# A change to a kernel

A Trainium2 kernel in raw Bass. Each change is traced through the code before it is run; then its result is given, and at the end why.

## The inputs

From the reference program:

~~~python
kernel_name = 'mk_gnn_ffn_d4_gnn_r16_923d71'
~~~

The reference program's inputs, by name, type and shape:

~~~text
x: float32 [625, 512]
src: int32 [10000]
dst: int32 [10000]
edge_attr_128: float32 [10000, 128]
node_vec1: float32 [625, 1]
L0_gnn_eps: float32 []
L0_gnn_W1: float32 [512, 1024]
L0_gnn_b1: float32 [1024]
L0_gnn_g1: float32 [1024]
L0_gnn_be1: float32 [1024]
L0_gnn_W2: float32 [1024, 512]
L0_gnn_b2: float32 [512]
L0_gnn_g2: float32 [512]
L0_gnn_be2: float32 [512]
L0_ffn_router_w: float32 [512, 8]
L0_ffn_w1: float32 [8, 512, 128]
L0_ffn_b1: float32 [8, 128]
L0_ffn_w2: float32 [8, 128, 512]
L0_ffn_b2: float32 [8, 512]
L0_ffn_gamma: float32 [8, 512]
L0_ffn_beta: float32 [8, 512]
L1_gnn_We: float32 [3, 128, 512]
L1_gnn_be: float32 [3, 512]
L1_gnn_eps: float32 [3]
L1_gnn_W1: float32 [3, 512, 512]
L1_gnn_b1: float32 [3, 512]
L1_gnn_W2: float32 [3, 512, 512]
L1_gnn_b2: float32 [3, 512]
L1_gnn_gamma: float32 [3, 512]
L1_gnn_beta: float32 [3, 512]
L1_gnn_Wf: float32 [512, 512]
L1_gnn_bf: float32 [512]
L1_ffn_w_gating: float32 [512, 6]
L1_ffn_gamma: float32 [512]
L1_ffn_w1: float32 [6, 512, 128]
L1_ffn_w2: float32 [6, 128, 512]
L2_gnn_f_w1: float32 [64, 16]
L2_gnn_f_b1: float32 [16]
L2_gnn_f_w2: float32 [16, 16]
L2_gnn_f_b2: float32 [16]
L2_gnn_s1_w: float32 [4, 16, 512]
L2_gnn_s1_b: float32 [4, 512]
L2_gnn_b1_w: float32 [4, 16, 512]
L2_gnn_b1_b: float32 [4, 512]
L2_gnn_wq: float32 [4, 512, 512]
L2_gnn_bq: float32 [4, 512]
L2_gnn_wk: float32 [4, 512, 512]
L2_gnn_bk: float32 [4, 512]
L2_gnn_wv: float32 [4, 512, 512]
L2_gnn_bv: float32 [4, 512]
L2_gnn_wo: float32 [4, 512, 512]
L2_gnn_bo: float32 [4, 512]
L2_gnn_s2_w: float32 [4, 16, 512]
L2_gnn_s2_b: float32 [4, 512]
L2_gnn_b2_w: float32 [4, 16, 512]
L2_gnn_b2_b: float32 [4, 512]
L2_gnn_m_w1: float32 [4, 512, 512]
L2_gnn_m_b1: float32 [4, 512]
L2_gnn_m_w2: float32 [4, 512, 512]
L2_gnn_m_b2: float32 [4, 512]
L2_ffn_router_w: float32 [64, 512]
L2_ffn_bias_corr: float32 [64]
L2_ffn_Wg: float32 [64, 512, 160]
L2_ffn_Wu: float32 [64, 512, 160]
L2_ffn_Wd: float32 [64, 160, 512]
L2_ffn_sWg: float32 [512, 512]
L2_ffn_sWu: float32 [512, 512]
L2_ffn_sWd: float32 [512, 512]
L3_gnn_W1: float32 [512, 512]
L3_gnn_b1: float32 [512]
L3_gnn_W2: float32 [512, 512]
L3_gnn_b2: float32 [512]
L3_ffn_gate_w: float32 [512, 8]
L3_ffn_gate_b: float32 [8]
L3_ffn_w1: float32 [8, 512, 1024]
L3_ffn_b1: float32 [8, 1024]
L3_ffn_w2: float32 [8, 1024, 512]
L3_ffn_b2: float32 [8, 512]
~~~

## The kernel

This version passes the check below. Parts that the changes do not touch are left out, as marked.

~~~python
import concourse.bass as bass
from concourse import mybir
from contextlib import ExitStack
F32 = mybir.dt.float32
BF16 = mybir.dt.bfloat16
I32 = mybir.dt.int32
U32 = mybir.dt.uint32
ALU = mybir.AluOpType
ACT = mybir.ActivationFunctionType
AX = mybir.AxisListType
N, E, D = 625, 10000, 512
R = 125
T = N // R
PARTS = ((0, 112), (112, R))
EC = E // R
HF = 313
NP = 2 * HF
KD = D // 128
NSLOT = 84
# ... lines 20 to 27 left out
    def mark(self, ins):
        ins.then_inc(self.sem, 1)
        self.n += 1
    def wait(self):
        self.engine.wait_ge(self.sem, self.n)
    def link(self, ins):
        self.mark(ins)
        self.wait()
class Ring:
    def __init__(self, readers, sems, slots):
        self.readers, self.sems, self.slots = readers, sems, slots
    def slot(self, j):
        return j % self.slots
    def wait_read(self, engine, j):
        who = self.readers[j]
        engine.wait_ge(self.sems[who], self.readers[:j + 1].count(who))
    def acquire(self, pe, j):
        if j >= self.slots:
            self.wait_read(pe, j - self.slots)
# ... lines 47 to 50 left out
def matmul_rows(nc, out, lhs, rhs, nk):
    for k in range(nk):
        last = nc.tensor.matmul(out, lhs(k), rhs(k), start=(k == 0), stop=(k == nk - 1))
    return last
def matmul_columns(nc, slot, m, lhs, rhs, nk):
    for k in range(nk):
        for a in range(2):
            last = nc.tensor.matmul(slot[0:m, a, 0:HF], lhs(k), rhs(k)[:, a * HF:(a + 1) * HF],
                                    start=(k == 0), stop=(k == nk - 1))
    return last
# ... lines 61 to 68 left out
def layer_norm_dve(nc, dve, b, chain, s, src, dst, eps_col=0, pre=None):
    for t in range(T):
        chain.mark(nc.vector.bn_stats(b.stats[0:R, t, :], src[:, t, :]))
    chain.wait()
    for t in range(T):
        chain.mark(nc.vector.bn_aggr(b.mv[0:R, t, :], b.stats[0:R, t, :]))
    chain.wait()
    nc.vector.tensor_copy(b.var[0:R, 0:T], b.mv[0:R, :, 1]).then_inc(s["stats_ready"], 1)
    dve.wait_ge(s["std_ready"], 1)
    chain.link(nc.vector.reciprocal(b.rstd[0:R, 0:T], b.std[0:R, 0:T]))
    for t in range(T):
        nc.vector.tensor_scalar(dst[:, t, :], src[:, t, :], b.mv[0:R, t, 0:1], b.rstd[0:R, t:t + 1],
                                ALU.subtract, ALU.mult).then_inc(s["xn_ready"], 1)
def layer_norm_act(nc, act, b, s, eps):
    act.wait_ge(s["stats_ready"], 1)
    nc.scalar.activation(b.std[0:R, 0:T], b.var[0:R, 0:T], ACT.Sqrt, bias=eps).then_inc(s["std_ready"], 1)
def transposes_pe(nc, pe, b, s, src, ready, banks=(6, 7), identity=None):
    for t in range(T):
        if ready is not None:
            pe.wait_ge(ready, t + 1)
        if t >= 2:
            pe.wait_ge(s["xt_ready"], t - 1)
        for k in range(KD):
            last = nc.tensor.transpose(b.ps[:, banks[t % 2], k * R:(k + 1) * R],
                                       src[:, t, k * 128:(k + 1) * 128], b.ident[0:R, 0:R])
        last.then_inc(s["transposed"], 1)
def transposes_act(nc, act, b, s, dst, banks=(6, 7)):
    for t in range(T):
        act.wait_ge(s["transposed"], t + 1)
        nc.scalar.activation(dst[:, :, t * R:(t + 1) * R],
                             b.ps[:, banks[t % 2], 0:KD * R].rearrange("p (k n) -> p k n", k=KD),
                             ACT.Copy).then_inc(s["xt_ready"], 1)
def semaphores(p, tag, *names):
    ctx = ExitStack()
    by_name = {n: ctx.enter_context(p.nc.semaphore(f"{tag}_{n}")) for n in names}
    p.open.append((ctx, by_name))
    return by_name
# ... lines 106 to 132 left out
def edges_block(nc, p, b, A):
    s = semaphores(p, "edge", "idx_in", "x_in", "cols_in", "iota_set", "ones_set", "constants", "pool_done", "chain",
# ... lines 135 to 141 left out
    KR, RG, RR, LG = 6, 4, 3, 4
# ... lines 143 to 161 left out
    with nc.Block(no_gpsimd_drain=True) as block:
        @block.sync
        def _(sp):
# ... lines 165 to 167 left out
            sp.dma_start(b.cols[:, :], A["cols"]).then_inc(s["cols_in"], 16)
# ... lines 169 to 178 left out
        def _(pool):
# ... lines 180 to 186 left out
            nc.gpsimd.memset(b.eps5[:, :], 1e-5).then_inc(s["pool_done"], 1)
            nc.gpsimd.memset(b.ident[:, :], 0.0).then_inc(s["ones_set"], 1)
# ... lines 189 to 193 left out
            nc.gpsimd.memset(b.XT[:, :, :], 0.0).then_inc(s["pool_done"], 1)
            nc.gpsimd.memset(b.GT[:, :], 0.0).then_inc(s["pool_done"], 1)
            nc.gpsimd.memset(b.CNT[:, :, N:NP], 0.0).then_inc(s["pool_done"], 1)
# ... lines 197 to 243 left out
        def _(dve):
# ... lines 245 to 340 left out
            v.tensor_copy(b.var[0:R, 0:T], b.mv[0:R, :, 1]).then_inc(s["stats_ready"], 1)
            i0, i1, i2, i3 = (b.slot_int[:, i, :] for i in range(4))
            f0, f1, f2 = (b.slot_float[:, i, :] for i in range(3))
# ... lines 344 to 355 left out
            v.tensor_copy(i3, f0).then_inc(s["unpacked"], 1)
# ... lines 357 to 362 left out
            for t in range(NSLOT):
# ... lines 364 to 367 left out
                if t == 1:
                    dve.wait_ge(s["std_ready"], 1)
                    c.link(v.reciprocal(b.rstd[0:R, 0:T], b.std[0:R, 0:T]))
                if 2 <= t < 2 + T:
                    k = t - 2
                    v.tensor_scalar(b.XN[0:R, k, :], b.X[0:R, k, :], b.mv[0:R, k, 0:1], b.rstd[0:R, k:k + 1],
                                    ALU.subtract, ALU.mult).then_inc(s["xn_ready"], 1)
# ... lines 375 to 379 left out
        def _(act):
            act.wait_ge(s["pool_done"], 1)
            act.wait_ge(s["stats_ready"], 1)
            nc.scalar.activation(b.std[0:R, 0:T], b.var[0:R, 0:T], ACT.Sqrt, bias=b.eps5[0:R, :])\
                .then_inc(s["std_ready"], 1)
            def distances(g):
                if g >= 2:
                    act.wait_ge(s["row_hot"], g - 1)
                for a in range(RG):
                    nc.scalar.activation(near[g % 2][:, a, :], b.iota[:, 0:R], ACT.Abs,
                                         bias=b.slot_near[:, RG * g + a:RG * g + a + 1]).then_inc(s["near"], 1)
            act.wait_ge(s["unpacked"], 1)
            distances(0)
            for g in range(groups):
# ... lines 394 to 398 left out
                nc.scalar.activation(row_hot[g % RR], near[g % 2], ACT.Relu, scale=-1.0, bias=1.0)\
# ... lines 400 to 402 left out
            for k in (0, 1):
                nc.scalar.activation(*counts_of(k), ACT.Copy).then_inc(s["cnt_act"], 1)
EARLY, LATE = 28, 16
def l0_gnn_block(nc, p, b, A):
    s = semaphores(p, "g0", "chain", "cnt_ready",
             "mm", "act", "dve", "bn_var", "bn_std", "bn_affine", "bn_done", "sum_ready", "out_t")
    ring = Ring(["act"] * 16, {"act": s["act"]}, 4)
    H1, H2 = 2 * D // 128, D // 128
    W1 = b.W[:, 0:4096].rearrange("p (k n) -> p k n", k=KD)
    W2 = b.W[:, 4096:8192].rearrange("p (k n) -> p k n", k=H1)
    C = b.col_of
    with nc.Block(no_gpsimd_drain=True) as block:
        @block.sync
        def _(sp):
            gamma = b.KT[:, :, :].rearrange("p k n -> p (k n)")[:, 0:2048]
            sp.dma_start(gamma, A["L0_ffn_gamma"][2048:4096].partition_broadcast(128)).then_inc(p.f0_gamma, 16)
            sp.wait_ge(s["mm"], H2 + H1)
            sp.dma_start(b.W[:, 0:4096], A["L0_ffn_w1"]).then_inc(p.f0_w1, 16)
            sp.wait_ge(s["mm"], H2 + H1 + H2)
            sp.dma_start(b.W[:, 4096:8192], A["L0_ffn_w2"]).then_inc(p.f0_w2, 16)
        @block.gpsimd
        def _(pool):
            slot = EARLY
            for m in range(H2 + H1 + H2):
                pool.wait_ge(s["mm"], m + 1)
                if m == H2:
                    for t in range(T):
                        nc.gpsimd.tensor_tensor(b.H[0:R, t, :], b.X[0:R, t, :], b.XN[0:R, t, :], ALU.add)\
                            .then_inc(s["sum_ready"], 1)
                n = 2 if m < H2 + H1 else 4
                gather_attributes(nc, pool, p, b, A, range(slot, slot + n))
                slot += n
        @block.vector
        def _(dve):
            c = Chain(dve, s["chain"])
            v = nc.vector
            c.mark(v.tensor_scalar(b.eps_col[0:R, :], b.eps_col[0:R, :], 1.0, None, ALU.add))
            for t in range(T):
# ... lines 441 to 459 stand in the diff
            c.mark(v.tensor_tensor(b.pick_f32[0:96, :], b.ident[0:96, 0:8], b.ident[0:96, 32:40], ALU.add))
            c.link(v.tensor_copy(rounded, b2))
            c.link(v.tensor_tensor(rest, b2, rounded, ALU.subtract))
            c.mark(v.tensor_tensor(b.pick[0:96, :], b.pick_f32[0:96, :], b.ident[0:96, 64:72], ALU.add))
            c.mark(v.tensor_copy(b.pieces[0:32, :], rounded[0:32, :]))
            c.mark(v.tensor_copy(b.pieces[32:64, :], rest[32:64, :]))
# ... lines 466 to 514 stand in the diff
                act.wait_ge(s["mm"], m + 1)
                nc.scalar.activation(halves(b.XT[:, m, :]), b.slot(ring.slot(m))[:, :, 0:HF], ACT.Copy)\
                    .then_inc(s["act"], 1)
            for m in range(H1 + H2):
# ... lines 519 to 538 stand in the diff
        c.mark(v.max(b.top_val[0:R, t, :], logits[:, t, :]))
    c.wait()
    for t in range(T):
        c.mark(v.max_index(b.top_idx[0:R, t, :], b.top_val[0:R, t, :], logits[:, t, :]))
    c.wait()
    c.mark(v.tensor_tensor(b.gate_tmp[0:R, :, 0:8], logits, b.top_val[0:R, :, 0:1].to_broadcast([R, T, 8]),
                           ALU.subtract))
# ... lines 546 to 558 left out
    c.link(v.reciprocal(b.few[0:R, 2, 0:T], b.few[0:R, 1, 0:T]))
    v.tensor_tensor(out, b.gate_tmp[0:R, :, 0:8], b.few[0:R, 2, 0:T].unsqueeze(2).to_broadcast([R, T, 8]),
                    ALU.mult).then_inc(s["gates_ready"], 1)
def experts_top2_act(nc, act, b, s):
    act.wait_ge(s["logits_shifted"], 1)
# ... lines 564 to 574 stand in the diff
    half = [x[:, :, :].rearrange("p k n -> p (k n)")[:, 0:2048] for x in (b.QT, b.KT)]
    gamma = [h[:, 512 * e:512 * (e + 1)] for h in half for e in range(4)]
    S = [b.H[0:R, :, :], b.V[0:R, :, :], b.P[0:R, :, 0:D]]
    C = b.col_of["f0b1"]
    with nc.Block(no_gpsimd_drain=True) as block:
# ... lines 580 to 583 left out
            sp.wait_ge(s["added"], TD * NE)
            for u in range(GATHER_RING):
                sp.wait_ge(p.attr_in[u], 16 * len(range(u, NSLOT, GATHER_RING)))
            sp.wait_ge(s["added_pool"], TP * NE)
        @block.vector
# ... lines 589 to 595 stand in the diff
            dve.wait_ge(s["logits_copied"], 1)
            experts_top2(nc, dve, None, c, b, b.logits[0:R, :, 0:8], b.gates[0:R, :, 0:8], s, 0)
            dve.wait_ge(s["gates_ready"], 1)
            def wait_added(e, t):
                if t < TD:
# ... lines 601 to 603 left out
            def statistics(e):
                sb = S[e % 3]
                for t in range(T):
# ... lines 607 to 610 left out
                    v.tensor_tensor(sb[:, t, :], b.XN[0:R, t, :], b.ps[0:R, 4 + j % 4, :], ALU.add)\
# ... lines 612 to 616 left out
                    c.mark(v.bn_stats(b.stats[0:R, t, :], sb[:, t, :]))
                c.wait()
                for t in range(T):
                    c.mark(v.bn_aggr(b.mv2[0:R, e % 2, t, :], b.stats[0:R, t, :]))
                c.wait()
                v.tensor_copy(b.var[0:R, 0:T], b.mv2[0:R, e % 2, :, 1]).then_inc(s["var_ready"], 1)
            def affine(e):
# ... lines 624 to 627 left out
                c.link(v.reciprocal(sc, b.std[0:R, 0:T]))
# ... lines 629 to 653 left out
        def _(pool):
            pool.wait_ge(p.f0_gamma, 32)
            slot, late = NSLOT - LATE, (3, 3, 2, 2, 2, 2, 2, 0)
            for e in range(NE):
# ... lines 658 to 667 left out
                    nc.gpsimd.tensor_tensor(b.X[0:R, t, :], b.X[0:R, t, :], S[e % 3][:, t, :], ALU.add)\
                        .then_inc(s["added_pool"], 1)
                gather_attributes(nc, pool, p, b, A, range(slot, slot + late[e]))
                slot += late[e]
        @block.tensor
# ... lines 673 to 685 stand in the diff
                                   lambda k: b.router[:, k * 8:(k + 1) * 8], KD)
            last.then_inc(s["logits"], 1)
            hidden(1)
# ... lines 689 to 695 stand in the diff
                        pe.wait_ge(s["y_read"], j - 3)
                    bank = b.ps[0:R, 4 + j % 4, :]
                    nc.tensor.matmul(bank, b.pick[0:96, e:e + 1].to_broadcast([96, R]), b.pieces, start=True, stop=False)
                    nc.tensor.matmul(bank, b.HT[:, e, t * R:(t + 1) * R], W2[:, e, :], start=False, stop=True)\
                        .then_inc(s["y_mm"], 1)
                if e + 2 < NE:
                    hidden(e + 2)
                if e == NE - 2:
                    pe.wait_ge(s["gates_ready"], 1)
                    for t in range(T):
                        last = nc.tensor.transpose(b.ps[0:8, t // 4, (t % 4) * 128:(t % 4) * 128 + R],
                                                   b.gates[0:R, t, 0:8], b.ident[0:R, 0:R])
# ... lines 708 to 710 left out
                if t >= 2:
                    pe.wait_ge(s["beta_added"], t - 1)
                nc.tensor.matmul(b.ps[0:R, 2 + t % 2, :], b.GT[:, t * R:(t + 1) * R], b.RB[:, 0:512],
                                 start=True, stop=True).then_inc(s["beta_mm"], 1)
# ... lines 715 to 726 stand in the diff
                act.wait_ge(s["var_ready"], e + 1)
                if e:
                    act.wait_ge(s["affine"], e)
                nc.scalar.activation(b.std[0:R, 0:T], b.var[0:R, 0:T], ACT.Sqrt, bias=b.eps6[0:R, :])\
                    .then_inc(s["std_e"], 1)
                if e + 2 < NE:
                    hidden_out(e + 2)
                act.wait_ge(s["affine"], e + 1)
                for t in range(T):
                    nc.scalar.activation(S[e % 3][:, t, :], S[e % 3][:, t, :], ACT.Identity,
                                         scale=b.aff[0:R, e % 2, 0, t:t + 1], bias=b.aff[0:R, e % 2, 1, t:t + 1])\
                        .then_inc(s["normed"], 1)
                if e == NE - 2:
                    act.wait_ge(s["gates_t"], 1)
                    gt = b.GT[0:8, 0:4 * R].rearrange("p (t n) -> p t n", t=4)
                    nc.scalar.activation(gt, b.ps[0:8, 0, :].rearrange("p (t n) -> p t n", t=4)[:, :, 0:R], ACT.Copy)\
                        .then_inc(s["gt_ready"], 1)
                    nc.scalar.activation(b.GT[0:8, 4 * R:N], b.ps[0:8, 1, 0:R], ACT.Copy).then_inc(s["gt_ready"], 1)
    close_retired(retired)
FIRST_NORM = ("plus_one", "cond_mm", "y_ready", "var", "std", "xt_mm", "v_mm", "v_out", "c_act")
FIRST_TILES = 3
def l1_gnn_block(nc, p, b, A, hb):
    retired = retire(p)
    s = semaphores(p, "g1", "chain", "transposed", "stored_act", "stored_dve", "we_in", "cols_in", "eps_ready", "zeros_ready",
                   "hb_ready", "hb_stored", "w12_in", "wf_in", "edge_mm", "pre_ready", "relu_ready", "hot_ready", "sum_mm",
                   "closed", "xt_act", "xt_dve", "m1_mm", "hidden", "m2_mm", "b2_added", "relu_done", "var", "std", "h_ready",
                   "next_row", "t_mm", "t_out", "wf_mm", "x_biased", "x_added", "vec_in", "angles", "embedded", "h1_mm", "h1", "cond_mm", "cond",
                   "gate_in", "scale_in", "w1_in", "w2_in", "xvar", "xstd", "hvar", "hstd", "xn_ready", "hn_ready",
# ... lines 755 to 757 left out
    p.g2 = dict(zip(FIRST_NORM, p.sems(*(f"g2_{x}" for x in FIRST_NORM))))
    g2 = p.g2
# ... lines 760 to 762 left out
    NL, GR, HR, PR, G = 3, 12, 8, 3, 4
    arrived = p.sems(*(f"g1_rows_in{u}" for u in range(GR)))
    w0 = NSLOT * 128
    We = [b.XN[:, i, :] for i in range(NL)]
    W1 = b.W[:, w0 + 512:w0 + 2560].rearrange("p (k n) -> p k n", k=KD)
    W2 = b.W[:, w0 + 2560:w0 + 4608].rearrange("p (k n) -> p k n", k=KD)
    Wf = b.W[:, 0:2048].rearrange("p (k n) -> p k n", k=KD)
    NEXT, B2, GAMMA, BETA = (b.RB[:, 512 * i:512 * (i + 1)] for i in range(4))
    GA, GB = (0, 3 * R), (3 * R, N)
    sums = b.ps[:, 3:8, :].rearrange("p t d -> p (t d)")
    edges = [x[:, :, :].rearrange("p k n -> p (k n)")[:, 512 * u:512 * (u + 1)] for x in (b.QT, b.KT, b.XT)
             for u in range(4)]
    pf = b.P[:, :, :].rearrange("p t n -> p (t n)")
# ... lines 776 to 785 left out
    C = b.col_of
# ... lines 787 to 804 left out
    with nc.Block(no_gpsimd_drain=True) as block:
        @block.sync
        def _(sp):
# ... lines 808 to 818 left out
            sp.dma_start(ph[:, 0:N], A["node_vec1"].partition_broadcast(NF)).then_inc(s["vec_in"], 16)
# ... lines 820 to 823 left out
            for layer in range(NL):
                for t in range(T):
                    sp.wait_ge(s["hb_ready"], T * layer + t + 1)
                    for lo, hi in PARTS:
                        sp.dma_start(hb[t * R + lo:t * R + hi, :], b.V[lo:hi, t, :]).then_inc(s["hb_stored"], 16)
# ... lines 829 to 871 left out
        def _(pool):
# ... lines 873 to 892 left out
            nc.gpsimd.memset(b.KT[:, :, N:NP], 0.0).then_inc(s["pad_zero"], 1)
        @block.tensor
        def _(pe):
# ... lines 896 to 903 left out
            def first(layer, m, bank, group, half):
                lo, hi = group
                if half and m >= 2:
                    pe.wait_ge(s["hidden"], 8 * layer + m - 1)
                matmul_rows(nc, b.ps[:, bank, 0:hi - lo], lambda k: W1[:, k, m * 128:(m + 1) * 128],
                            lambda k: b.XT[:, k, lo:hi], KD).then_inc(s["m1_mm"], 1)
            def second(layer, t):
                if t >= 2:
                    pe.wait_ge(s["b2_added"], T * layer + t - 1)
                for k in range(KD):
                    pe.wait_ge(s["hidden"], 8 * layer + (0 if t < 3 else 4) + k + 1)
                    last = nc.tensor.matmul(b.ps[0:R, 6 + t % 2, :], b.HT[:, k, t * R:(t + 1) * R], W2[:, k, :],
                                            start=(k == 0), stop=(k == KD - 1))
                last.then_inc(s["m2_mm"], 1)
# ... lines 918 to 933 left out
            def embed(w, rhs, m, done):
                matmul_columns(nc, b.slot(1), m, lambda k: w, lambda k: rhs, 1).then_inc(s[done], 1)
            def normed_turned(t):
                pe.wait_ge(s["xn_ready"], t + 1)
# ... lines 938 to 951 left out
            def expert_hidden(x, half):
                lo, hi = (GA, GB)[half]
# ... lines 954 to 956 left out
                matmul_rows(nc, b.ps[:, 2 * (x % 2) + half, 0:hi - lo], lambda k: FW1[:, x, k, :],
                            lambda k: b.XT[:, k, lo:hi], KD).then_inc(s["e_mm"], 1)
# ... lines 959 to 967 left out
            def next_condition(t):
                if t == 0:
                    pe.wait_ge(g2["plus_one"], 1)
# ... lines 971 to 978 left out
                last.then_inc(g2["cond_mm"], 1)
            def next_turned(t):
                pe.wait_ge(g2["y_ready"], t + 1)
# ... lines 982 to 984 left out
                last.then_inc(g2["xt_mm"], 1)
            def next_value(t):
                if t == 0:
                    pe.wait_ge(p.g2_qkv, 16)
                pe.wait_ge(g2["c_act"], t + 1)
                matmul_rows(nc, b.ps[0:R, 1 + t, :], lambda k: b.XT[:, k, t * R:(t + 1) * R], lambda k: WV[:, k, :], KD)\
                    .then_inc(g2["v_mm"], 1)
# ... lines 992 to 1104 left out
        def _(act):
            def root(layer, t):
                act.wait_ge(s["var"], 1 + T * layer + t + 1)
                nc.scalar.activation(b.std[0:R, t:t + 1], b.mv[0:R, t, 1:2], ACT.Sqrt, bias=b.eps5[0:R, :])\
                    .then_inc(s["std"], 1)
            def hidden_out(layer, m, bank, group, half):
                lo, hi = group
                act.wait_ge(s["m1_mm"], 8 * layer + 4 * half + m + 1)
                nc.scalar.activation(b.HT[:, m, lo:hi], b.ps[:, bank, 0:hi - lo], ACT.Relu,
                                     bias=b.lcols[:, 4 * layer + m:4 * layer + m + 1]).then_inc(s["hidden"], 1)
            def rectified(layer, t):
                act.wait_ge(s["b2_added"], T * layer + t + 1)
                nc.scalar.activation(b.V[0:R, t, :], b.V[0:R, t, :], ACT.Relu).then_inc(s["relu_done"], 1)
# ... lines 1118 to 1122 left out
            def row_root(var, std, out, mv, t):
                act.wait_ge(s[var], t + 1)
                nc.scalar.activation(out[0:R, t:t + 1], mv[0:R, t, 1:2], ACT.Sqrt, bias=b.eps5[0:R, :])\
                    .then_inc(s[std], 1)
            def next_root(t):
                act.wait_ge(g2["var"], t + 1)
                nc.scalar.activation(b.std[0:R, t:t + 1], b.mv[0:R, t, 1:2], ACT.Sqrt, bias=b.eps5[0:R, :])\
                    .then_inc(g2["std"], 1)
            def next_turned_out(t):
                act.wait_ge(g2["xt_mm"], t + 1)
                nc.scalar.activation(b.XT[:, :, t * R:(t + 1) * R],
                                     b.ps[:, 1 + t, 0:KD * R].rearrange("p (k n) -> p k n", k=KD), ACT.Copy)\
                    .then_inc(g2["c_act"], 1)
# ... lines 1136 to 1150 left out
            def expert_out(x, half):
                lo, hi = (GA, GB)[half]
# ... lines 1153 to 1155 left out
            for g in range(len(groups)):
# ... lines 1157 to 1160 left out
                if g == 5:
                    act.wait_ge(s["var"], 1)
# ... lines 1163 to 1165 left out
            for layer in range(NL):
                for t in range(USED):
                    n = USED * layer + t
                    act.wait_ge(s["pre_ready"], n + 1)
                    nc.scalar.activation(edges[n % GR], edges[n % GR], ACT.Relu).then_inc(s["relu_ready"], 1)
# ... lines 1171 to 1175 left out
                for t in range(0, T, 2):
                    act.wait_ge(s["closed"], T * layer + t + 1)
                    nc.scalar.activation(b.XT[:, :, t * R:(t + 1) * R], tile_sums(t), ACT.Copy).then_inc(s["xt_act"], 1)
# ... lines 1179 to 1185 left out
                if layer == 1:
                    act.wait_ge(s["h1_mm"], 1)
                    nc.scalar.activation(halves(emb_hidden), b.slot(1)[0:16, :, 0:HF], ACT.Silu,
                                         bias=b.cols[0:16, C["f_b1"]:C["f_b1"] + 1]).then_inc(s["h1"], 1)
# ... lines 1190 to 1195 left out
                if layer == 1:
                    act.wait_ge(s["cond_mm"], 1)
                    nc.scalar.activation(halves(b.GT[0:64, :]), b.slot(1)[0:64, :, 0:HF], ACT.Identity,
                                         bias=b.cols[0:64, C["f_b2"]:C["f_b2"] + 1]).then_inc(s["cond"], 1)
# ... lines 1200 to 1228 left out
            for x in range(2, NE):
                for half in range(2):
                    expert_out(x, half)
                if x == 2:
                    act.wait_ge(s["cnt_max"], 1)
                    nc.scalar.activation(b.LOGC[0:R, :, :], b.P[0:R, :, :], ACT.Ln).then_inc(s["log_ready"], 1)
            for n in range(2):
                act.wait_ge(p.g2_affine[n], 32)
                nc.scalar.activation(b.affine[n][0:32, 0:D], b.affine[n][0:32, 0:D], ACT.Identity,
                                     bias=b.ident[0:32, 16:17]).then_inc(g2["plus_one"], 1)
# ... lines 1239 to 1249 left out
        def _(dve):
# ... lines 1251 to 1287 left out
            def stream_added(t):
                dve.wait_ge(s["wf_mm"], t + 1)
                dve.wait_ge(s["x_biased"], t + 1)
                v.tensor_tensor(b.X[0:R, t, :], b.X[0:R, t, :], b.ps[0:R, 4 + t % 2, :], ALU.add).then_inc(s["x_added"], 1)
                dve.wait_ge(s["x_added"], t + 1)
                c.link(v.bn_stats(b.stats[0:R, t, :], b.X[0:R, t, :]))
                v.bn_aggr(b.mv[0:R, t, :], b.stats[0:R, t, :]).then_inc(s["xvar"], 1)
            def stream_normed(t):
                dve.wait_ge(s["xstd"], t + 1)
                c.link(v.reciprocal(b.rstd[0:R, t:t + 1], b.std[0:R, t:t + 1]))
                v.tensor_scalar(b.XN[0:R, t, :], b.X[0:R, t, :], b.mv[0:R, t, 0:1], b.rstd[0:R, t:t + 1], ALU.subtract,
                                ALU.mult).then_inc(s["xn_ready"], 1)
                dve.wait_ge(s["xn_ready"], t + 1)
                c.link(v.bn_stats(b.stats[0:R, t, :], b.XN[0:R, t, :]))
                v.bn_aggr(b.mv2[0:R, 0, t, :], b.stats[0:R, t, :]).then_inc(s["hvar"], 1)
                dve.wait_ge(s["hvar"], t + 1)
                dve.wait_ge(s["t_mm"], t + 1)
                c.mark(v.scalar_tensor_tensor(b.H[0:R, t, :], b.XN[0:R, t, :], b.mv2[0:R, 0, t, 0:1], SCALE[0:R, :],
                                              ALU.subtract, ALU.mult))
# ... lines 1307 to 1387 left out
            v.tensor_copy(b.var[0:R, 0:T], b.mv[0:R, :, 1]).then_inc(s["var"], 1)
# ... lines 1389 to 1488 left out
def l2_gnn_block(nc, p, b, A):
    retired = retire(p)
    p.f2_in, p.f2_weights, p.f2_stored = p.sems("f2_in", "f2_weights_in", "f2_rows_stored")
    s = semaphores(p, "g2", "chain", "k_mm", "q_mm", "qb_mm", "qb_out", "c_dve", "score_mm", "score_read", "shift", "exp",
                   "p_ready", "pt_mm", "pt_out", "ot_mm", "ot_out", "o_mm", "h1_added", "m1_mm", "m2_mm", "h2_added",
                   "bo_added", "mb2_added", "stats")
# ... lines 1495 to 1498 left out
    P = [b.P[0:R, u, :] for u in range(5)]
# ... lines 1500 to 1502 left out
    GA, GB = (0, 3 * R), (3 * R, N)
    scale = 128.0 ** -0.5
# ... lines 1505 to 1511 left out
    def bias(layer, i):
# ... lines 1513 to 1515 left out
    with nc.Block(no_gpsimd_drain=True) as block:
# ... lines 1517 to 1565 left out
        def _(pe):
            def acquire(q, i):
                if i >= 4 and (q or i - 4 >= T1[0]):
                    if ITEMS[i - 4] == "act":
                        pe.wait_ge(s["c_act"], act_done(q, i - 4))
                    else:
                        pe.wait_ge(s["c_dve"], dve_done(q, i - 4))
# ... lines 1573 to 1589 left out
            def columns(q, i, m, w, group, done):
                acquire(q, i)
                lo, hi = group
# ... lines 1593 to 1649 left out
            def second(layer, t):
                if t == 0:
                    pe.wait_ge(s["ot_out"], NJ * (layer + 1))
                elif t == 1:
                    pe.wait_ge(s["h1_added"], T * (layer + 1))
                else:
                    pe.wait_ge(s["h2_added"], T * layer + t - 1)
                for k in range(KD):
                    pe.wait_ge(s["c_act"], act_done(layer + 1, (M1A if t < 3 else M1B) + k))
                    last = nc.tensor.matmul(b.ps[0:R, 4 + t % 2, :], b.HT[:, k, t * R:(t + 1) * R], M2[:, k, :],
                                            start=(k == 0), stop=(k == KD - 1))
                last.then_inc(s["m2_mm"], 1)
# ... lines 1662 to 1733 left out
        def _(act):
            def plus_one(layer, n):
                act.wait_ge(p.g2_affine[n], 32 * (layer + 1))
                nc.scalar.activation(b.affine[n][0:32, 0:D], b.affine[n][0:32, 0:D], ACT.Identity,
                                     bias=b.ident[0:32, 16:17]).then_inc(s["plus_one"], 1)
# ... lines 1739 to 1747 left out
            def key_out(layer, m, i, group, half):
                lo, hi = group
# ... lines 1750 to 1752 left out
            def hidden_out(layer, m, i, group, half):
                lo, hi = group
                act.wait_ge(s["m1_mm"], 8 * layer + 4 * half + m + 1)
                nc.scalar.activation(b.HT[:, m, lo:hi], b.ps[:, i % 4, 0:hi - lo], ACT.Relu, bias=bias(layer, 8 + m))\
                    .then_inc(s["c_act"], 1)
# ... lines 1758 to 1823 left out
        def _(dve):
# ... lines 1825 to 1875 left out
            for layer in range(NL):
# ... lines 1877 to 1885 left out
                for i in range(NJ):
# ... lines 1887 to 1894 left out
                    v.tensor_tensor_reduce(
                        out=halves(P[i % 5]), in0=b.slot(0)[0:R, :, 0:HF], in1=halves(b.LOGC[0:R, t, :]),
                        scale=1.0, scalar=-3e38, op0=ALU.add, op1=ALU.max,
# ... lines 1898 to 1929 left out
def l2_experts_block(nc, p, b, A, r):
    retired = retire(p)
    NE, NG, TG, K, NS = r.ne, 8, 4, r.k, r.ns
# ... lines 1933 to 1952 left out
    in_slot, slot = (table(3008 + 32 * i, T * K) for i in range(2))
# ... lines 1954 to 1966 left out
    with nc.Block(no_gpsimd_drain=True) as block:
# ... lines 1968 to 1994 left out
        def _(pe):
            def unit(j):
                m, lo, hi = units[j]
# ... lines 1998 to 2190 left out
        self.bias = [b.lcols[:, 0:8], b.lcols[:, 8:16]]
# ... lines 2192 to 2201 left out
def l2_routed_blocks(nc, p, b, A, r):
    retired = retire(p)
    HE, HM = 160, 128
    NS, WR, RR, GR, YR, LAG = r.ns, r.WR, r.RR, r.GR, 4, 7
    W1 = b.H[:, :, :].rearrange("p t n -> p (t n)")[:, 0:2048]
    W2 = b.P[:, :, :].rearrange("p t n -> p (t n)")[:, 0:2048]
# ... lines 2208 to 2353 left out
def l3_block(nc, p, b, A, r2, r3):
# ... lines 2355 to 2366 left out
    W1, W2 = (x[:, :, :].rearrange("p t n -> p (t n)")[:, 0:2048].rearrange("p (k n) -> p k n", k=KD)
# ... lines 2368 to 2384 left out
    found, in_slot, slot = (lf[0:R, 3040 + 12 * i:3040 + 12 * i + T * K] for i in range(3))
# ... lines 2386 to 2665 left out
def l3_routed_block(nc, p, b, A, r):
    NS, U, GR, YR, H2 = r.ns, 2, r.GR, 4, 2 * D // 128
# ... lines 2668 to 2670 left out
    W1 = [x.rearrange("p (k n) -> p k n", k=KD) for x in r.w_first]
    W2 = [x.rearrange("p (k n) -> p k n", k=H2) for x in r.w_second]
# ... lines 2673 to 2675 left out
    with nc.Block(no_gpsimd_drain=True) as block:
# ... lines 2677 to 2720 left out
        def _(act):
            for sl in range(NS):
                u = sl % U
                act.wait_ge(w1_in[u], 32 * (sl // U + 1))
                for m in range(H2):
# ... lines 2726 to 2728 left out
                    nc.scalar.activation(hT[u][:, m, :], b.ps[:, 1 + m % 4, 0:128], ACT.Relu,
                                         bias=r.bias[u][:, m:m + 1]).then_inc(s["hidden_ready"], 1)
# ... lines 2731 to 2785 left out
        b.ps = ctx.enter_context(nc.psum_tensor("ps", [128, 8, 512], F32))
        b.slot = lambda j: b.ps[:, 2 * j:2 * j + 2, :]
        b.X = sb("X", [128, T, D])
        b.XN = sb("XN", [128, T, D])
        b.H = sb("H", [128, T, D])
        b.V = sb("V", [128, T, D])
        b.XT = sb("XT", [128, KD, NP])
        b.HT = sb("HT", [128, 8, NP])
        b.QT = sb("QT", [128, KD, NP])
# ... lines 2795 to 2797 left out
        b.P = sb("P", [128, T, NP])
        b.W = sb("W", [128, 16384])
        b.RB = sb("RB", [128, 2048])
        b.ident, b.tri = sb("ident", [128, 128]), sb("tri", [128, 128])
# ... lines 2802 to 2806 left out
        b.cols = sb("cols", [128, sum(n for _, n in _COLS)])
# ... lines 2808 to 2813 left out
        b.eps5, b.eps6, b.half_pi = sb("eps5", [128, 1]), sb("eps6", [128, 1]), sb("half_pi", [128, 1])
        b.eps_col = sb("eps_col", [128, 1])
        b.stats, b.mv, b.mv2 = sb("stats", [128, T, 6]), sb("mv", [128, T, 2]), sb("mv2", [128, 2, T, 2])
        b.var, b.std, b.rstd = sb("var", [128, 8]), sb("std", [128, 8]), sb("rstd", [128, 8])
        b.aff = sb("aff", [128, 2, 2, T])
        b.bn_st, b.bn_mv = sb("bn_st", [128, 8, 2, 6]), sb("bn_mv", [128, 8, 2])
        b.bn_var, b.bn_std = sb("bn_var", [128, 8]), sb("bn_std", [128, 8])
        b.bn_scale, b.bn_bias = sb("bn_scale", [128, 8]), sb("bn_bias", [128, 8])
# ... lines 2822 to 2834 left out
        b.gathered = [qt[:, 512 * u:512 * (u + 1)] for u in range(SLOT_UNROLL)]
# ... lines 2836 to 2875 left out
def _layout(inputs):
# ... lines 2877 to 2894 left out
    cols = [col(a["L0_gnn_b1"]), col(a["L0_gnn_g1"]), col(a["L0_gnn_be1"]), col(a["L0_gnn_b2"]), col(a["L0_gnn_g2"]),
# ... lines 2896 to 2959 left out
~~~

## The check

Each version is built for the chip and then run in the instruction-level simulator with its race detector on. The run must end, and the outputs must be finite and agree with the reference within bounds. A version can fail by a data race, a semaphore race, a deadlock, NaN or inf, wrong values, a read of memory that it has not written, or a refusal by the build. The simulator fills memory that was never written with NaN and refuses most reads of bytes that still belong to an earlier tile.

## Change 1, to the kernel above

~~~diff
--- before.py
+++ after.py
@@ -441,19 +441,18 @@
                 c.link(v.tensor_copy(b.P[0:R, t, :], b.CNT[0:R, t, :]))
                 v.scalar_tensor_tensor(b.P[0:R, t, t * R:(t + 1) * R], b.ident[0:R, 0:R], b.eps_col[0:R, 0:1],
                                        b.CNT[0:R, t, t * R:(t + 1) * R], ALU.mult, ALU.add).then_inc(s["cnt_ready"], 1)
-            def batch_norm(buf, nm, g, be, done_jobs, n):
-                for m in range(nm):
-                    dve.wait_ge(s["act"], done_jobs + m + 1)
-                    c.mark(v.bn_stats(b.bn_st[:, m, 0, :], buf[:, m, 0:HF]))
-                    c.link(v.bn_stats(b.bn_st[:, m, 1, :], buf[:, m, HF:N]))
-                    c.link(v.bn_aggr(b.bn_mv[:, m, :], b.bn_st[:, m, :, :].rearrange("p a c -> p (a c)")))
-                v.tensor_copy(b.bn_var[:, 0:nm], b.bn_mv[:, 0:nm, 1]).then_inc(s["bn_var"], 1)
-                dve.wait_ge(s["bn_std"], n)
-                c.link(v.reciprocal(b.bn_scale[:, 0:nm], b.bn_std[:, 0:nm]))
-                c.link(v.tensor_tensor(b.bn_scale[:, 0:nm], b.bn_scale[:, 0:nm], b.cols[:, g:g + nm], ALU.mult))
-                c.link(v.tensor_tensor(b.bn_bias[:, 0:nm], b.bn_scale[:, 0:nm], b.bn_mv[:, 0:nm, 0], ALU.mult))
-                v.tensor_tensor(b.bn_bias[:, 0:nm], b.cols[:, be:be + nm], b.bn_bias[:, 0:nm], ALU.subtract)\
-                    .then_inc(s["bn_affine"], 1)
+            def batch_norm(i, buf, m, g, be):
+                dve.wait_ge(s["act"], H2 + i + 1)
+                c.mark(v.bn_stats(b.bn_st[:, m, 0, :], buf[:, m, 0:HF]))
+                c.link(v.bn_stats(b.bn_st[:, m, 1, :], buf[:, m, HF:N]))
+                v.bn_aggr(b.bn_mv[:, m, :], b.bn_st[:, m, :, :].rearrange("p a c -> p (a c)")).then_inc(s["bn_var"], 1)
+                dve.wait_ge(s["bn_var"], i + 1)
+                dve.wait_ge(s["bn_std"], i + 1)
+                scale, bias = b.bn_scale[:, m:m + 1], b.bn_bias[:, m:m + 1]
+                c.link(v.reciprocal(scale, b.bn_std[:, m:m + 1]))
+                c.link(v.tensor_tensor(scale, scale, b.cols[:, g + m:g + m + 1], ALU.mult))
+                c.link(v.tensor_tensor(bias, scale, b.bn_mv[:, m, 0:1], ALU.mult))
+                v.tensor_tensor(bias, b.cols[:, be + m:be + m + 1], bias, ALU.subtract).then_inc(s["bn_affine"], 1)
             b2 = b.RB[0:96, 512:1024]
             rest, rounded = b.V[0:96, 0, :], b.V[0:96, 1, 0:256].bitcast(BF16)
             dve.wait_ge(p.f0_rows, 80)
@@ -466,49 +465,62 @@
             c.link(v.tensor_copy(rounded[64:96, :], rest[64:96, :]))
             c.link(v.tensor_tensor(rest[64:96, :], rest[64:96, :], rounded[64:96, :], ALU.subtract))
             c.mark(v.tensor_copy(b.pieces[64:96, :], rest[64:96, :]))
-            batch_norm(b.HT, H1, C["g1"], C["be1"], H2, 1)
-            batch_norm(b.QT, H2, C["g2"], C["be2"], H2 + H1, 2)
-            for t in range(T):
-                dve.wait_ge(s["out_t"], t + 1)
-                dve.wait_ge(s["sum_ready"], t + 1)
-                v.tensor_tensor(b.X[0:R, t, :], b.H[0:R, t, :], b.ps[0:R, t % 4, :], ALU.add).then_inc(s["dve"], 1)
+            for m in range(H1):
+                batch_norm(m, b.HT, m, C["g1"], C["be1"])
+            for m in range(H2):
+                batch_norm(H1 + m, b.QT, m, C["g2"], C["be2"])
         @block.tensor
         def _(pe):
+            def gathered(m, k):
+                for a in range(2):
+                    last = nc.tensor.matmul(b.slot(ring.slot(m))[:, a, 0:HF], b.XN[0:R, k, m * 128:(m + 1) * 128],
+                                            b.P[0:R, k, a * HF:(a + 1) * HF], start=(k == 0), stop=(k == T - 1))
+                return last
+            def second(m, k):
+                for a in range(2):
+                    last = nc.tensor.matmul(b.slot(ring.slot(H2 + H1 + m))[:, a, 0:HF], W2[:, k, m * 128:(m + 1) * 128],
+                                            b.HT[:, k, a * HF:(a + 1) * HF], start=(k == 0), stop=(k == H1 - 1))
+                return last
+            for k in range(2):
+                pe.wait_ge(s["cnt_ready"], k + 1)
+                for m in range(H2):
+                    gathered(m, k)
             for m in range(H2):
-                ring.acquire(pe, m)
-                for k in range(T):
-                    if m == 0:
-                        pe.wait_ge(s["cnt_ready"], k + 1)
-                    for a in range(2):
-                        last = nc.tensor.matmul(b.slot(ring.slot(m))[:, a, 0:HF], b.XN[0:R, k, m * 128:(m + 1) * 128],
-                                                b.P[0:R, k, a * HF:(a + 1) * HF], start=(k == 0), stop=(k == T - 1))
+                for k in range(2, T):
+                    pe.wait_ge(s["cnt_ready"], k + 1)
+                    last = gathered(m, k)
                 last.then_inc(s["mm"], 1)
             pe.wait_ge(p.g0_weights, 32)
             for m in range(H1):
                 ring.acquire(pe, H2 + m)
-                if m == 0:
-                    ring.wait_read(pe, H2 - 1)
-                matmul_columns(nc, b.slot(ring.slot(H2 + m)), 128, lambda k: W1[:, k, m * 128:(m + 1) * 128],
-                               lambda k: b.XT[:, k, :], KD).then_inc(s["mm"], 1)
-            for m in range(H2):
+                for k in range(KD):
+                    if m == 0:
+                        ring.wait_read(pe, k)
+                    for a in range(2):
+                        last = nc.tensor.matmul(b.slot(ring.slot(H2 + m))[:, a, 0:HF], W1[:, k, m * 128:(m + 1) * 128],
+                                                b.XT[:, k, a * HF:(a + 1) * HF], start=(k == 0), stop=(k == KD - 1))
+                last.then_inc(s["mm"], 1)
+            for m in range(2):
+                ring.acquire(pe, H2 + H1 + m)
+                for k in range(H1 - 1):
+                    pe.wait_ge(s["bn_done"], k + 1)
+                    second(m, k)
+            pe.wait_ge(s["bn_done"], H1)
+            for m in range(2):
+                second(m, H1 - 1).then_inc(s["mm"], 1)
+            for m in range(2, H2):
                 ring.acquire(pe, H2 + H1 + m)
                 for k in range(H1):
-                    if m == 0:
-                        pe.wait_ge(s["bn_done"], k + 1)
-                    for a in range(2):
-                        last = nc.tensor.matmul(b.slot(ring.slot(H2 + H1 + m))[:, a, 0:HF],
-                                                W2[:, k, m * 128:(m + 1) * 128], b.HT[:, k, a * HF:(a + 1) * HF],
-                                                start=(k == 0), stop=(k == H1 - 1))
+                    last = second(m, k)
                 last.then_inc(s["mm"], 1)
-            for t in range(T):
-                if t >= 4:
-                    pe.wait_ge(s["dve"], t - 3)
-                for k in range(KD):
-                    if t == 0:
-                        pe.wait_ge(s["bn_done"], H1 + k + 1)
-                    last = nc.tensor.transpose(b.ps[0:R, t % 4, k * 128:(k + 1) * 128],
-                                               b.QT[:, k, t * R:(t + 1) * R], b.ident[:, :])
-                last.then_inc(s["out_t"], 1)
+            ring.wait_read(pe, H2 + H1 + 2)
+            for k in range(KD):
+                pe.wait_ge(s["bn_done"], H1 + k + 1)
+                for t in range(T):
+                    last = nc.tensor.transpose(b.ps[0:R, t, k * 128:(k + 1) * 128], b.QT[:, k, t * R:(t + 1) * R],
+                                               b.ident[:, :])
+                    if k == KD - 1:
+                        last.then_inc(s["out_t"], 1)
         @block.scalar
         def _(act):
             for m in range(H2):
@@ -519,20 +531,15 @@
                 j = H2 + m
                 act.wait_ge(s["mm"], j + 1)
                 buf, mm, col = (b.HT, m, C["b1"] + m) if m < H1 else (b.QT, m - H1, C["b2"] + m - H1)
-                if m == H1:
-                    act.wait_ge(s["mm"], j + 1)
                 nc.scalar.activation(halves(buf[:, mm, :]), b.slot(ring.slot(j))[:, :, 0:HF], ACT.Identity,
                                      bias=b.cols[:, col:col + 1]).then_inc(s["act"], 1)
-                if m == H1 - 1 or m == H1 + H2 - 1:
-                    n, nm = (1, H1) if m == H1 - 1 else (2, H2)
-                    act.wait_ge(s["bn_var"], n)
-                    nc.scalar.activation(b.bn_std[:, 0:nm], b.bn_var[:, 0:nm], ACT.Sqrt, bias=b.eps5[:, :])\
-                        .then_inc(s["bn_std"], 1)
-                    act.wait_ge(s["bn_affine"], n)
-                    act.wait_ge(s["act"], j + 1)
-                    for q in range(nm):
-                        nc.scalar.activation(buf[:, q, :], buf[:, q, :], ACT.Relu, scale=b.bn_scale[:, q:q + 1],
-                                             bias=b.bn_bias[:, q:q + 1]).then_inc(s["bn_done"], 1)
+                act.wait_ge(s["bn_var"], m + 1)
+                nc.scalar.activation(b.bn_std[:, mm:mm + 1], b.bn_mv[:, mm, 1:2], ACT.Sqrt, bias=b.eps5[:, :])\
+                    .then_inc(s["bn_std"], 1)
+                act.wait_ge(s["bn_affine"], m + 1)
+                act.wait_ge(s["act"], j + 1)
+                nc.scalar.activation(buf[:, mm, :], buf[:, mm, :], ACT.Relu, scale=b.bn_scale[:, mm:mm + 1],
+                                     bias=b.bn_bias[:, mm:mm + 1]).then_inc(s["bn_done"], 1)
 def experts_top2(nc, dve, act_unused, c, b, logits, out, s, count):
     v = nc.vector
     for t in range(T):
@@ -564,11 +571,12 @@
     nc.scalar.activation(b.gate_tmp[0:R, :, 0:8], b.gate_tmp[0:R, :, 0:8], ACT.Exp).then_inc(s["gates_exp"], 1)
 def l0_ffn_block(nc, p, b, A):
     retired = retire(p)
-    s = semaphores(p, "f0", "chain", "stats_ready", "std_ready", "xn_ready", "transposed", "xt_ready",
+    s = semaphores(p, "f0", "chain", "x_ready", "xvar", "xstd", "xaffine", "xn_ready", "transposed", "xt_ready",
              "logits", "logits_copied", "logits_shifted", "gates_exp", "gates_ready", "gates_t", "gt_ready", "beta_mm", "beta_added",
              "hidden_mm", "hidden_ready", "y_mm", "y_read", "var_ready", "std_e", "affine", "normed", "scaled", "added",
              "added_pool")
     NE, TD = 8, 3
+    GA = 3 * R
     TP = T - TD
     W1 = b.W[:, 0:4096].rearrange("p (e k f) -> p e k f", e=NE, k=KD)
     W2 = b.W[:, 4096:8192].rearrange("p (e n) -> p e n", e=NE)
@@ -589,7 +597,22 @@
         def _(dve):
             c = Chain(dve, s["chain"])
             v = nc.vector
-            layer_norm_dve(nc, dve, b, c, s, b.X[0:R, :, :], b.XN[0:R, :, :])
+            def stream_added(t):
+                v.tensor_tensor(b.X[0:R, t, :], b.H[0:R, t, :], b.ps[0:R, t, :], ALU.add).then_inc(s["x_ready"], 1)
+                dve.wait_ge(s["x_ready"], t + 1)
+                c.link(v.bn_stats(b.stats[0:R, t, :], b.X[0:R, t, :]))
+                v.bn_aggr(b.mv[0:R, t, :], b.stats[0:R, t, :]).then_inc(s["xvar"], 1)
+            def stream_affine(t):
+                dve.wait_ge(s["xvar"], t + 1)
+                dve.wait_ge(s["xstd"], t + 1)
+                c.link(v.reciprocal(b.rstd[0:R, t:t + 1], b.std[0:R, t:t + 1]))
+                v.scalar_tensor_tensor(b.var[0:R, t:t + 1], b.mv[0:R, t, 0:1], -1.0, b.rstd[0:R, t:t + 1], ALU.mult,
+                                       ALU.mult).then_inc(s["xaffine"], 1)
+            stream_added(0)
+            for t in range(1, T):
+                stream_added(t)
+                stream_affine(t - 1)
+            stream_affine(T - 1)
             dve.wait_ge(s["logits"], 1)
             v.tensor_copy(b.logits[0:R, :, 0:8], b.ps[0:R, 5, 0:40].rearrange("p (t e) -> p t e", t=T))\
                 .then_inc(s["logits_copied"], 1)
@@ -673,13 +696,27 @@
         def _(pe):
             def hidden(e):
                 if e >= 2:
-                    pe.wait_ge(s["hidden_ready"], e - 1)
+                    pe.wait_ge(s["hidden_ready"], e)
                 matmul_columns(nc, b.slot(e % 2), 128, lambda k: W1[:, e, k, :], lambda k: b.XT[:, k, :], KD)\
                     .then_inc(s["hidden_mm"], 1)
-            transposes_pe(nc, pe, b, s, b.XN[0:R, :, :], s["xn_ready"])
-            pe.wait_ge(s["xt_ready"], T)
+            def first_hidden(bank, lo, hi, tiles):
+                pe.wait_ge(s["xt_ready"], tiles)
+                matmul_rows(nc, b.ps[:, bank, 0:hi - lo], lambda k: W1[:, 0, k, :], lambda k: b.XT[:, k, lo:hi], KD)\
+                    .then_inc(s["hidden_mm"], 1)
+            def stream_turned(t):
+                pe.wait_ge(s["xn_ready"], t + 1)
+                if t >= 2:
+                    pe.wait_ge(s["xt_ready"], t - 1)
+                for k in range(KD):
+                    last = nc.tensor.transpose(b.ps[:, 6 + t % 2, k * R:(k + 1) * R], b.XN[0:R, t, k * 128:(k + 1) * 128],
+                                               b.ident[0:R, 0:R])
+                last.then_inc(s["transposed"], 1)
+            for t in range(4):
+                stream_turned(t)
             pe.wait_ge(p.f0_w1, 16)
-            hidden(0)
+            first_hidden(0, 0, GA, 3)
+            stream_turned(4)
+            first_hidden(1, GA, N, T)
             pe.wait_ge(p.f0_rows, 80)
             for t in range(T):
                 last = matmul_rows(nc, b.ps[0:R, 5, t * 8:(t + 1) * 8], lambda k: b.XT[:, k, t * R:(t + 1) * R],
@@ -689,7 +726,7 @@
             pe.wait_ge(p.f0_w2, 16)
             pe.wait_ge(s["logits_copied"], 1)
             for e in range(NE):
-                pe.wait_ge(s["hidden_ready"], e + 1)
+                pe.wait_ge(s["hidden_ready"], e + 2)
                 for t in range(T):
                     j = e * T + t
                     if j >= 4:
@@ -715,12 +752,37 @@
         @block.scalar
         def _(act):
             def hidden_out(e):
-                act.wait_ge(s["hidden_mm"], e + 1)
+                act.wait_ge(s["hidden_mm"], e + 2)
                 nc.scalar.activation(halves(b.HT[:, e, :]), b.slot(e % 2)[:, :, 0:HF], ACT.Relu,
                                      bias=b.cols[:, C + e:C + e + 1]).then_inc(s["hidden_ready"], 1)
-            layer_norm_act(nc, act, b, s, b.eps5[0:R, :])
-            transposes_act(nc, act, b, s, b.XT)
-            hidden_out(0)
+            def stream_root(t):
+                act.wait_ge(s["xvar"], t + 1)
+                nc.scalar.activation(b.std[0:R, t:t + 1], b.mv[0:R, t, 1:2], ACT.Sqrt, bias=b.eps5[0:R, :])\
+                    .then_inc(s["xstd"], 1)
+            def stream_normed(t):
+                act.wait_ge(s["xaffine"], t + 1)
+                nc.scalar.activation(b.XN[0:R, t, :], b.X[0:R, t, :], ACT.Identity, scale=b.rstd[0:R, t:t + 1],
+                                     bias=b.var[0:R, t:t + 1]).then_inc(s["xn_ready"], 1)
+            def stream_turned(t):
+                act.wait_ge(s["transposed"], t + 1)
+                nc.scalar.activation(b.XT[:, :, t * R:(t + 1) * R],
+                                     b.ps[:, 6 + t % 2, 0:KD * R].rearrange("p (k n) -> p k n", k=KD), ACT.Copy)\
+                    .then_inc(s["xt_ready"], 1)
+            def first_hidden_out():
+                act.wait_ge(s["hidden_mm"], 1)
+                nc.scalar.activation(b.HT[:, 0, 0:GA], b.ps[:, 0, 0:GA], ACT.Relu, bias=b.cols[:, C:C + 1])\
+                    .then_inc(s["hidden_ready"], 1)
+                act.wait_ge(s["hidden_mm"], 2)
+                nc.scalar.activation(b.HT[:, 0, GA:N], b.ps[:, 1, 0:N - GA], ACT.Relu, bias=b.cols[:, C:C + 1])\
+                    .then_inc(s["hidden_ready"], 1)
+            stream_root(0)
+            stream_normed(0)
+            for t in range(1, T):
+                stream_root(t)
+                stream_turned(t - 1)
+                stream_normed(t)
+            stream_turned(T - 1)
+            first_hidden_out()
             experts_top2_act(nc, act, b, s)
             hidden_out(1)
             for e in range(NE):
~~~

### Trace

1. Diff in order.
- g0 vector: `batch_norm` runs per column chunk i (12 calls). It touches `bn_st`, `bn_mv`, `bn_scale`, `bn_bias` and the semaphores `bn_var`, `bn_std`, `bn_affine`. The final X loop, with its waits on `out_t` and `sum_ready`, is removed.
- g0 tensor: gathers are interleaved over four slots (8 banks), `XT` is waited for chunk by chunk, jobs 12 and 13 are interleaved, and transposes go k-outer into banks 0 to 4.
- g0 scalar: Sqrt and Relu run per chunk.
- f0 semaphores: `x_ready`, `xvar`, `xstd`, `xaffine` replace two names.
- f0 vector: X = H + ps, then streamed statistics and a bias in `b.var`.
- f0 tensor: streamed transposes in banks 6 and 7, and expert 0 hidden split over banks 0 and 1. Hidden counts shift by one.
- f0 scalar: the matching stream, with XN written here.

2. Gathers. H1 = 8, H2 = 4. Jobs 0 to 3 take banks 0-1, 2-3, 4-5 and 6-7. Each bank has one group, with `start=(k == 0)` and stop at k = 4. Does interleaving clear another group's bits? The Trainium skill's PSUM page puts the clear at bank × quadrant, and the groups have separate banks. `cnt_ready` is waited at k+1 before each k. This closes.

3. Jobs 4 to 11. Job 4 acquires with act ≥ 1. At m = 0, `ring.wait_read(pe, k)` gives act ≥ 1, 2, 3, 4, which are exactly the copies that write `XT[:, k]`. Job 5 follows act ≥ 4. Job 11 needs act ≥ 8, raised by the read of job 7, which in turn needs, of PE, only mm ≥ 8 (the norms of jobs 4 to 6 come before it on scalar). No cycle.

4. Per-chunk norm at i = 0. Vector waits act ≥ 5, raised by the Identity of job 4. Two `bn_stats` are linked, then `bn_aggr` raises `bn_var` to 1. Scalar writes `bn_std[:, 0]` and raises `bn_std` to 1. Vector computes scale and bias and raises `bn_affine` to 1, then scalar applies Relu. Vector's own read of `bn_mv` follows `dve.wait_ge(s["bn_var"], i + 1)`. At i = 8 column 0 is reused: act ≥ 13 comes from an Identity issued behind Relu 0 on scalar's strict FIFO, and Sqrt 0 was covered by `bn_std` ≥ 1. At i = 11 vector waits act ≥ 16, the total of 4+12. The first `bias` write was observed by scalar through `bn_affine` before it raised the later `bn_std`, so the rewrite is ordered.

5. Jobs 12 to 15. Job 12 needs act ≥ 9 and `bn_done` ≥ 1 to 7. Job 13 needs act ≥ 10, then both need `bn_done` ≥ 8. Scalar reaches these from jobs 4 to 11 without needing mm ≥ 13. Both closing matmuls increment mm, giving 13 and 14. Jobs 14 and 15 wait act ≥ 11 and 12. The weights were loaded behind `p.g0_weights`, and the W reloads still wait mm ≥ 12 and 16.

6. Transposes. Do banks 0 to 4 overlap unread jobs? Job 14 holds banks 4 and 5; `ring.wait_read(pe, H2 + H1 + 2)` waits act ≥ 15. Job 15 is in 6 and 7, untouched. QT chunk k is awaited with `bn_done` ≥ 9+k. Transposes do not accumulate, so column strips in one bank may interleave. The output [125, 128] at 4 × 128 fp32 fills exactly one bank.

7. Crossing into f0. Vector reads `b.ps[0:R, t, :]` and `b.H` with no wait in f0. For the PE side: the old code read X in f0 right after vector's last X write, and PE reads XN in g0 with no wait after vector wrote it in the edge block. The block end therefore orders vector's work with its consumers, and PE's transposes sit behind the same join.

8. Pool side. `H = X + XN` is issued at mm ≥ 5, followed by the waits up to mm ≥ 16 and the gathers. The former `dve.wait_ge(s["sum_ready"], t + 1)` is gone, and nothing printed waits on `sum_ready`. Vector then reads H and overwrites X, and scalar overwrites XN. Ordering rests on the block join under `no_gpsimd_drain=True`. In f0, sync explicitly waits `added_pool`, which hints at caution, yet it also waits vector's `added`. On the other side, `tensor_copy(b.P[0:R, t, :], b.CNT[0:R, t, :])` reads the CNT pad that Pool memset in the edge block, with no wait in g0; a wait in the omitted edge lines may cover it. An all-engine barrier built of drains with increments would order Pool's compute, leaving the flag to concern descriptor work. The Trainium skill does not say what the flag omits. In time, Pool's sums precede eleven further mm waits, so values are sound. This stays the open risk.

9. f0 stream. Vector: added 0, added 1, affine 0, and so on. Scalar: root 0, normed 0 (xaffine 1), root 1 (xvar 2), turned 0 (transposed 1), normed 1. PE's turned 0 needs xn_ready 1. PE at t = 3 needs xn_ready 4 and xt_ready 2; scalar's turned 2 precedes normed 3. `first_hidden(0, ...)` waits xt_ready 3, reached at scalar's t = 3. Turned 4 needs xn_ready 5, which does not depend on expert work. No deadlock.

10. Math. `var` = (mean × -1) × rstd, and Identity(rstd·X + var) is the normalization. rstd is linked before use. The next `b.var` write, in `statistics`, follows logits, hence every normed read.

11. PSUM in f0. Bank 0 is overwritten after xt_ready 3, so after x_ready 1. Bank 1 and banks 2-3 (hidden(1)) and bank 4 come after xt_ready 5, past all five additions. Bank 5 is guarded by `logits_copied`. Banks 6 and 7 had their last transposed reads before xt_ready 5.

12. Counts. hidden_mm and hidden_ready total 9. hidden(2) waits ready ≥ 2, both halves of expert 0. hidden(7) waits 7, which is expert 5. The output loop waits e+2, last 9. `hidden_out(e)` waits e+2. Column ranges 0:375 and 375:625 cover all token reads; XT's pad column was written in g0. Sync lines that might use the old counts are left out.

13. Weighing. Every printed count and bank closes. The riskiest new access is vector's read of `b.H` and write of `b.X` after Pool's sum, ordered only by the end of `with nc.Block(no_gpsimd_drain=True)`. If that join leaves Pool's compute outside, a data race is met first. The forecast is a pass, with that race as the alternative.

Verdict before the run: it passes the check (chance of passing: 64 in 100).

### Result

The version failed with a data race.

~~~text
RaceCondition: Single-core race (core 0)
READ(H) without proper synchronization with prior op WRITE(H) which is Pool instruction #57, but this READ is only synchronized with Pool instructions through #20.
Prior Instruction I-2485 :  PL TensorTensor wait:S[g0_mm]>=5 out=[dt.float32@H_set:[[2560, 125], [1, 512]]] in=[dt.float32@X_set:[[2560, 125], [1, 512]], dt.float32@XN_set:[[2560, 125], [1, 512]]] op=AluOpType.add  update:S[g0_sum_ready]++1
Current Instruction I-3238 : DVE TensorTensor out=[dt.float32@X_set:[[2560, 125], [1, 512]]] in=[dt.float32@H_set:[[2560, 125], [1, 512]], dt.float32@ps_set:[[4096, 125], [1, 512]]] op=AluOpType.add  update:S[f0_x_ready]++1
~~~

## Trying a fix

Step 8 found this fault as its open risk: Pool #57 writes `H` and raises `g0_sum_ready`, while vector's `f0_x_ready` add is ordered with Pool only through #20. The repair is to restore a `sum_ready` wait on vector before g0 ends; X and XN depend on it too.

~~~diff
--- before.py
+++ after.py
@@ -470,4 +470,5 @@
             for m in range(H2):
                 batch_norm(H1 + m, b.QT, m, C["g2"], C["be2"])
+            dve.wait_ge(s["sum_ready"], T)
         @block.tensor
         def _(pe):
~~~

The five sums raise `sum_ready` to exactly T, so one wait covers every tile of H and Pool's reads of X and XN. Scalar's XN writes follow through `x_ready` and `xaffine`. Pool's sums need only mm ≥ 5, reached without this wait, so no cycle arises. The same add reads banks that PE filled, and `out_t` has no waiter either; the block end likely orders PE, since the flag names only gpsimd. That and left-out lines are the remaining risk. Chance of passing: 82 in 100.

The patched version passed the check.

The run confirms that the one wait closes the reported race and that no second fault lay behind it; the patched version was not run on a chip. It is a cure: one `wait_ge` at T replaces five stepwise waits, and the change stays whole. Vector gives up only the freedom to leave g0 before the sums end. It also supports the "likely" about PE's banks, since vector's printed code reads them with no wait on `out_t`; the lines between the blocks are not printed. No run tested another place.

## Why change 1 failed

The end of a block opened with `nc.Block(no_gpsimd_drain=True)` does not order Pool's compute with the next block. That rule comes from the message, and the flag's name points to it. Before the change, the vector loop's `dve.wait_ge(s["sum_ready"], t + 1)`, which stood directly before the same addition, protected the read.

On a chip, engines are ordered only by semaphores, as the Trainium skill's overview states, and nothing printed waits on `sum_ready`. Pool issues the sums eleven jobs before the last `mm` increment, so they would likely be finished in time. Harm is possible but not shown (not run).

The trace in hindsight. Step 8 reached the right pair and noted that nothing printed waits on `sum_ready`. It then supposed "An all-engine barrier built of drains with increments would order Pool's compute", which no printed line supports. Its second ground, "Pool's sums precede eleven further mm waits, so values are sound", concerns timing, and a race detector asks for order.

The printed code gave the hint. The flag is `no_gpsimd_drain=True`, and f0's sync queue ends with `sp.wait_ge(s["added_pool"], TP * NE)`, an explicit wait for Pool's compute. Step 8 discounted that wait because `added` is awaited too.

Step 7's conclusion for the tensor engine stands: the patched version passed although vector reads the transposes in `b.ps` with no printed wait on `out_t`. Its grounds do not show it, and the premise that PE reads XN "with no wait" is false. Tensor's read of XN in g0 is covered by `pe.wait_ge(s["cnt_ready"], k + 1)`, whose increments vector issues after its XN writes. Vector reading its own X says nothing about Pool. Neither shows that a block end orders Pool.

The counts of steps 3 to 6 and 12 hold on recount.

To carry over. When a consumer of a Pool result moves past the end of a block opened with `no_gpsimd_drain=True` and its semaphore wait is deleted, require another ordering path from that Pool result to the consumer, such as a wait on its increment, direct or through an engine that waited for it, or an explicit drain on Pool before the block ends. Do not credit the end of a block opened with `no_gpsimd_drain=True` with ordering Pool's compute.
